# A change to a kernel

A Trainium2 kernel in Tile. Each change is traced through the code before it is run; then its result is given, and at the end why.

## The inputs

The reference program's inputs, by name, type and shape:

~~~text
x: float32 [32, 112, 256]
ctx_1024: float32 [32, 375, 256]
L0_attn_W_qkv: float32 [256, 768]
L0_attn_W_out: float32 [256, 256]
L0_xattn_Wq: float32 [256, 256]
L0_xattn_Wkv: float32 [256, 512]
L0_xattn_Wo: float32 [256, 256]
L0_xattn_rel_bias: float32 [32, 16]
L0_ffn_router_w: float32 [8, 256]
L0_ffn_gate_w: float32 [8, 256, 512]
L0_ffn_gate_b: float32 [8, 512]
L0_ffn_up_w: float32 [8, 256, 512]
L0_ffn_up_b: float32 [8, 512]
L0_ffn_down_w: float32 [8, 512, 256]
L0_ffn_down_b: float32 [8, 256]
~~~

## The kernel

This version passes the check below. Parts that the changes do not touch are left out, as marked.

~~~python
from contextlib import ExitStack
from functools import partial
import numpy as np
import concourse.bass as bass
import concourse.tile as tile
from concourse import mybir
from concourse.masks import make_identity
from concourse._compat import with_exitstack
F32 = mybir.dt.float32
I32 = mybir.dt.int32
AF = mybir.ActivationFunctionType
ALU = mybir.AluOpType
AX = mybir.AxisListType
PSUM = bass.MemoryType.PSUM
DRAM = bass.MemoryType.DRAM
B, S, D = 32, 112, 256
H, DH = 16, 16
K = 375
WINDOW = 64
NBUCKET = 32
E, FF = 8, 512
P = 128
GB = 4
NG = B // GB
GT = GB * S
KC = 125
NKC = K // KC
NC2 = D // P
NFC = FF // P
NREL = S + K - 1
MASKED = -1.0e30
FAR = 3.0e38
EPS = 1e-5
NX = 5
NWARM = 24
LAG = 4
CAP = B * S
EARLY = 6
NFIRST = 10
NPAIR = 14
NHALF = 15
NT = NPAIR + NHALF
NB = 2 * NPAIR + NHALF
TOK = B * S
ROW = D + 1 + E
NONE = E * CAP
IN_ORDER = {mybir.EngineType.PE, mybir.EngineType.DVE, mybir.EngineType.Activation}
FILLS = 28
WROW = NC2 * FF * 2 + NFC * D + 2 * NFC
def _bucket(rel):
    n = abs(rel)
    starts = (12, 16, 23, 32, 46, 64, 91)
    b = n if n < 8 else 8 + sum(n >= s for s in starts)
    return b + (16 if rel > 0 else 0)
def _one_hot_buckets():
    t = np.zeros((NBUCKET, NREL), np.float32)
    for j in range(NREL):
        t[_bucket(K - 1 - j), j] = 1.0
    return t
def _head_parity():
    odd = (np.arange(P) // DH) % 2
    return np.stack([1 - odd, odd], 1).astype(np.float32)
# ... lines 63 to 80 left out
):
    nc = tc.nc
    const = ctx.enter_context(tc.tile_pool(name="const", bufs=1))
    resid = ctx.enter_context(tc.tile_pool(name="resid", bufs=1))
    slots = ctx.enter_context(tc.tile_pool(name="slots", bufs=1, space=DRAM))
    xs = {}
    taken = resid.tile([P, E], F32, name="taken")
    xslots = slots.tile([NONE + 1, ROW], F32, name="xslots")
    def load_x(g):
        xs[g] = resid.tile([S, GB, D], F32, tag="x", name=f"x{g}", bufs=NX)
        nc.sync.dma_start(xs[g], x[g * GB:(g + 1) * GB].rearrange("b s d -> s b d"))
    load_x(0)
    ident = const.tile([P, P], F32, name="ident")
    make_identity(nc, ident)
    par = const.tile([P, 2], F32, name="par")
    nc.sync.dma_start(par, parity)
    loose = {}
    def pool_order():
        traced = nc.cur_bb.bb.instructions
        mark, before_these, these, group = traced[-1], [], [], None
        def queue():
            nonlocal mark, before_these, these, group
            k = len(traced)
            while traced[k - 1] is not mark:
                k -= 1
            mark = traced[-1]
            for ins in traced[k:]:
                if ins.engine != mybir.EngineType.Pool:
                    continue
                own = loose.get(ins.name)
                if own is None or own != group:
                    before_these, these, group = these or before_these, [], own
                these.append(ins)
                for other in before_these:
                    tc.add_manual_dep(
                        ins, other.name,
                        mybir.DependencyInfo(
                            mybir.DependencyClass.NoSync, mybir.DependencyReason.DATA
                        ),
                        reason="order",
                    )
        return queue
    keep = ctx.enter_context(tc.tile_pool(name="keep", bufs=1))
    small = ctx.enter_context(tc.tile_pool(name="small", bufs=3))
    dram = ctx.enter_context(tc.tile_pool(name="dram", bufs=1, space=DRAM))
    ps_sc = ctx.enter_context(tc.tile_pool(name="ps_sc", bufs=4, space=PSUM))
    ps_tr = ctx.enter_context(tc.tile_pool(name="ps_tr", bufs=2, space=PSUM))
    ps_pj = ctx.enter_context(tc.tile_pool(name="ps_pj", bufs=2, space=PSUM))
    def whole(name, shape, pattern, base=0, channel=0):
        i = keep.tile(shape, I32, tag="whole", name=f"{name}_i")
        nc.gpsimd.iota(i, pattern=pattern, base=base, channel_multiplier=channel)
        f = keep.tile(shape, F32, name=name)
        nc.gpsimd.tensor_copy(f, i)
        return f
    def over(v, shape, axis):
        return v.unsqueeze(axis).to_broadcast(shape)
    def row_of(ap):
        return bass.IndirectOffsetOnAxis(ap=ap, axis=0)
    with ExitStack() as att, ExitStack() as own_att:
        wpool = att.enter_context(tc.tile_pool(name="wpool", bufs=1))
        one = att.enter_context(tc.tile_pool(name="one", bufs=1))
        two = att.enter_context(tc.tile_pool(name="two", bufs=2))
        selfp = own_att.enter_context(tc.tile_pool(name="selfp", bufs=1, side="right"))
        def weight(name, ap, n, pool=wpool):
            t = pool.tile([P, NC2, n], F32, tag=name, name=name)
            nc.sync.dma_start(t, ap.rearrange("(c p) n -> p c n", p=P))
            return t
        w_qkv_sb = weight("w_qkv_sb", w_qkv, 3 * D, selfp)
        w_out_sb = weight("w_out_sb", w_out, D, selfp)
        hot = two.tile([NBUCKET, NREL], F32, tag="ct", name="hot")
        nc.sync.dma_start(hot, one_hot)
        rb = wpool.tile([NBUCKET, H], F32, name="rb")
# ... lines 153 to 156 left out
        rw_sb = keep.tile([P, NC2, 32], F32, name="rw_sb")
        db_sb = keep.tile([64, D], F32, name="db_sb")
        gates_sb = keep.tile([S, 2, 2, 32], F32, name="gates_sb")
# ... lines 160 to 166 left out
        neghalf = keep.tile([S, GB], F32, name="neghalf")
        nc.gpsimd.memset(neghalf, -0.5)
        normed = {}
        def first_norm():
            xg = xs[0]
            st = small.tile([S, GB, nc.vector.BN_STATS_DIM], F32, tag="st", name="st_first")
            mv = small.tile([S, GB, nc.vector.BN_AGGR_DIM], F32, tag="mv", name="mv_first")
            rstd = small.tile([S, GB], F32, tag="rstd", name="rstd_first")
            shift = small.tile([S, GB], F32, tag="shift", name="shift_first")
            xn = selfp.tile([S, GB, D], F32, tag="xn", name="xn_first")
# ... lines 177 to 200 left out
        warm = ps_pj.tile([P, P], F32, tag="pj", name="warm")
        for _ in range(NWARM):
            nc.tensor.matmul(warm, ident, ident, start=True, stop=True)
        first_norm()
        wmask = selfp.tile([S, S], F32, name="wmask")
        nc.gpsimd.memset(wmask, 0.0)
        nc.gpsimd.affine_select(
            out=wmask, in_=wmask, compare_op=ALU.is_ge, fill=MASKED,
            base=0, pattern=[[-1, S]], channel_multiplier=1,
        )
        nc.gpsimd.affine_select(
            out=wmask, in_=wmask, compare_op=ALU.is_gt, fill=MASKED,
            base=WINDOW, pattern=[[1, S]], channel_multiplier=-1,
        )
        before = keep.tile([S, E, E], F32, name="before")
        nc.gpsimd.memset(before, 1.0)
        nc.gpsimd.affine_select(
            out=before, in_=before, compare_op=ALU.is_gt, fill=0.0,
            base=0, pattern=[[1, E], [-1, E]], channel_multiplier=0,
        )
        earlier = keep.tile([S, S], F32, name="earlier")
        nc.gpsimd.memset(earlier, 1.0)
        nc.gpsimd.affine_select(
            out=earlier, in_=earlier, compare_op=ALU.is_gt, fill=0.0,
            base=0, pattern=[[1, S]], channel_multiplier=-1,
        )
        ones = keep.tile([S, P], F32, name="ones")
# ... lines 228 to 230 left out
        zeros = wpool.tile([P, ROW], F32, name="zeros")
        nc.gpsimd.memset(zeros, 0.0)
        nc.sync.dma_start(xslots[NONE:NONE + 1, :], zeros[0:1, :])
        for h in range(2):
            nc.sync.dma_start(out[TOK + h * P:TOK + (h + 1) * P, :], zeros[:, :D])
        number = whole("number", [S, B], [[S, B]], channel=1)
        bias = wpool.tile([S, H, K], F32, name="bias")
        def spread_bias():
            vps = ps_pj.tile([P, 512], F32, tag="pj", name="vps")
            nc.tensor.matmul(vps[:H, :NREL], rb, hot, start=True, stop=True)
            by_rel = two.tile([H, NREL], F32, tag="ct", name="by_rel")
            nc.vector.tensor_copy(by_rel, vps[:H, :NREL])
            by_rel_d = dram.tile([H, NREL], F32, name="by_rel_d")
            nc.sync.dma_start(by_rel_d, by_rel)
            nc.sync.dma_start(
                bias,
                bass.AP(
                    tensor=by_rel_d.tensor, offset=by_rel_d.offset,
                    ap=[[1, S], [NREL, H], [1, K]],
                ),
            )
        all_sent, scored = [], {}
        def follow(ins, others, reason):
            for other in others:
                tc.add_manual_dep(
                    ins, other.name,
                    mybir.DependencyInfo(mybir.DependencyClass.Sync, mybir.DependencyReason.DATA),
                    reason=reason,
                )
        def padded(name, rows, n, pool=wpool):
            t = pool.tile([rows, n, H, 2 * DH], F32, name=name)
            nc.gpsimd.memset(t, 0.0)
            nc.gpsimd.memset(t[:, :, :, DH:DH + 1], 1.0)
            return t
        v_self = padded("v_self", S, GB, selfp)
        outs = [one.tile([P, 2, 2, NC2, P], F32, name=f"outs{i}") for i in range(2)]
# ... lines 267 to 270 left out
        def norm(g, n, b2):
            xg = xs[g]
            if b2 == 0:
                normed[g, n] = (
                    small.tile([S, GB, nc.vector.BN_STATS_DIM], F32, tag="st", name=f"st{g}_{n}"),
                    small.tile([S, GB, nc.vector.BN_AGGR_DIM], F32, tag="mv", name=f"mv{g}_{n}"),
# ... lines 277 to 283 left out
            rstd = small.tile([S, GB], F32, tag="rstd", name=f"rstd{g}_{n}")
            shift = small.tile([S, GB], F32, tag="shift", name=f"shift{g}_{n}")
# ... lines 286 to 290 left out
        def scale(g, n, b2):
            if b2 == 0:
                tag, width = ("xr", ROW) if n == 3 else ("xn", D)
                pool = keep if n == 3 else selfp
                xn = pool.tile([S, GB, width], F32, tag=tag, name=f"xn{g}_{n}")
# ... lines 296 to 304 left out
        def norm_t(g, n, c):
            if c == 0:
                normed[g, n].append(keep.tile([P, NC2, GT], F32, tag="xnT", name=f"xnT{g}_{n}"))
            xn, xnT = normed[g, n]
            tp = ps_pj.tile([P, GB, S], F32, tag="pj", name=f"tp{g}_{n}_{c}")
            for b in range(GB):
                nc.tensor.transpose(tp[:, b, :], xn[:, b, c * P:(c + 1) * P], ident[:S, :S])
            nc.scalar.copy(xnT[:, c, :], tp.rearrange("p b s -> p (b s)"))
        def project(ps, w, xT):
            for k in range(NC2):
                nc.tensor.matmul(ps, w[:, k, :], xT[:, k, :], start=(k == 0), stop=(k == NC2 - 1))
        def by_parity(dst, ps, at_once=False):
            nc.scalar.mul(dst[:, 0, :], ps, par[:, 0:1])
            if at_once:
                nc.vector.tensor_scalar(dst[:, 1, :], ps, par[:, 1:2], None, op0=ALU.mult)
            else:
                nc.scalar.mul(dst[:, 1, :], ps, par[:, 1:2])
        def self_q(g, c):
            q = selfp.tile([P, GT], F32, tag=f"q_self{c}", name=f"q_self{g}_{c}")
            ps = ps_pj.tile([P, GT], F32, tag="pj", name=f"qps{g}_{c}")
            project(ps, w_qkv_sb[:, :, c * P:(c + 1) * P], normed[g, 1][1])
            nc.scalar.mul(q, ps, DH ** -0.5)
            self_in[g, c] = [q]
        def self_k(g, c):
            k = selfp.tile([P, 2, GT], F32, tag=f"k_self{c}", name=f"k_self{g}_{c}")
            ps = ps_pj.tile([P, GT], F32, tag="pj", name=f"kps{g}_{c}")
            project(ps, w_qkv_sb[:, :, D + c * P:D + (c + 1) * P], normed[g, 1][1])
            by_parity(k, ps, g == 0)
            self_in[g, c].append(k)
        def heads(v):
            return v.rearrange("q (h d) -> q h d", d=DH)
        def self_v(g, b2):
            xnT = normed[g, 1][1]
            ps = ps_pj.tile([S, 2, D], F32, tag="pj", name=f"vps{g}_{b2}")
# ... lines 339 to 349 left out
        def cross_queries(g, c):
            if c == 0:
                cross_q[g] = two.tile([P, NC2, 2, GT], F32, tag="q_cross", name=f"q_cross{g}")
            ps = ps_pj.tile([P, GT], F32, tag="pj", name=f"q2ps{g}_{c}")
            project(ps, wq_sb[:, :, c * P:(c + 1) * P], normed[g, 2][1])
            by_parity(cross_q[g][:, c], ps, g == 0)
        def load_context(g, b):
            ct = two.tile([P, NC2, K], F32, tag="ct", name=f"ct{g}_{b}")
            nc.sync.dma_start(ct, ctx_t[g * GB + b].rearrange("(c p) k -> p c k", p=P))
            keys[g, b] = [ct]
        def cross_k(g, b, c):
            if c == 0:
                keys[g, b].append(two.tile([P, NC2, K], F32, tag="kT", name=f"kT{g}_{b}"))
            ct, kT = keys[g, b]
            ps = ps_pj.tile([P, K], F32, tag="pj", name=f"k2ps{g}_{b}_{c}")
            project(ps, wkv_sb[:, :, c * P:(c + 1) * P], ct)
            nc.scalar.copy(kT[:, c, :], ps)
        def cross_v(g, b, js):
            ct = keys[g, b][0]
            ps = ps_pj.tile([KC, len(js), D], F32, tag="pj", name=f"v2ps{g}_{b}_{js[0]}")
# ... lines 370 to 379 left out
        def scores(cross, selfs):
            name = "_".join(str(v) for part in (cross or (), *selfs) for v in part)
            w = two.tile([S, 4, K + S], F32, tag="w", name=f"w{name}", bufs=3)
            low = small.tile([S, 3, 4], F32, tag="low", name=f"low{name}")
            at = K if cross else 0
            sc = [ps_sc.tile([S, 512], F32, tag="sc", name=f"sc{name}_{r}") for r in range(4)]
# ... lines 386 to 428 left out
        def weigh(cross, selfs, j, w):
            n = NKC if cross else 0
            if j == 0:
                name = "_".join(str(v) for part in (cross or (), *selfs) for v in part)
                wT = two.tile([KC, NKC + 1, 4, S], F32, tag="wT", name=f"wT{name}", bufs=3)
# ... lines 434 to 440 left out
            tp = ps_tr.tile([KC, 4, S], F32, tag="tr", name=f"{kind}tr{wT.name}_{j}")
# ... lines 442 to 444 left out
        def average(half, cross, own):
            sides = [("c", cross)] * bool(cross) + [("s", own)] * bool(own)
            av = ps_pj.tile(
# ... lines 448 to 470 left out
        def divide(cross, own):
            out_t, n = avs[cross, own], bool(cross) + bool(own)
            by_q = one.tile([P, 2, 2, 8, 2 * DH], F32, tag="by_q", name=f"by_q{len(queries)}")
# ... lines 474 to 478 left out
            tot = small.tile([P, 32], F32, tag="tot_av", name=f"tot_av{len(queries)}")
# ... lines 480 to 485 left out
        def turn(cross, own):
            out_t, by_q, n = avs[cross, own], queries[cross, own], bool(cross) + bool(own)
            for i in range(n):
                nc.vector.transpose(
                    out_t[:, i, 0].rearrange("q c k -> q (c k)"),
                    by_q[:, i, :, :, 0:DH].rearrange("q p m d -> q m p d"),
                )
        def attended(cross, own):
# ... lines 494 to 496 left out
            ps = ps_pj.tile([S, len(sides), D], F32, tag="pj", name=f"ops{name}")
# ... lines 498 to 508 left out
        def logits(g):
            xnT = normed[g, 3][1]
            ps = ps_pj.tile([P, S], F32, tag="pj", name=f"lgps{g}")
            for k in range(NC2):
                for b in range(GB):
                    nc.tensor.matmul(
                        ps[32 * b:32 * b + 32, :], rw_sb[:, k, :], xnT[:, k, b * S:(b + 1) * S],
                        start=(k == 0), stop=(k == NC2 - 1),
                    )
            lT = small.tile([P, S], F32, tag="lT", name=f"lT{g}", bufs=1)
            nc.scalar.copy(lT, ps)
            probs[g] = lT
        def choose(g):
            ps = ps_pj.tile([S, GB, 32], F32, tag="pj", name=f"lg{g}")
            nc.tensor.transpose(ps.rearrange("s b e -> s (b e)"), probs[g], ident)
            lg = ps[:, :, :E]
            top = small.tile([S, GB], F32, tag="top", name=f"top{g}")
            pr = small.tile([S, GB, E], F32, tag="pr", name=f"pr{g}")
            nc.vector.tensor_reduce(top, lg, AX.X, ALU.max)
            nc.vector.tensor_tensor(
                pr, lg, top.unsqueeze(2).to_broadcast([S, GB, E]), op=ALU.subtract
            )
            nc.scalar.activation(pr, pr, AF.Exp)
            probs[g] = [pr]
        def rank(g):
            pr = probs[g][0]
            tot = small.tile([S, GB], F32, tag="tot", name=f"tot{g}")
# ... lines 536 to 542 left out
            gt = small.tile(four, F32, tag="gt", name=f"gt{g}", bufs=1)
            eq = small.tile(four, F32, tag="eq", name=f"eq{g}", bufs=1)
# ... lines 545 to 547 left out
        def front(g):
            pr, gt, eq = probs[g]
            nc.gpsimd.tensor_tensor(
                eq, eq, before.unsqueeze(1).to_broadcast(four), op=ALU.mult
            )
            nc.gpsimd.tensor_tensor(gt, gt, eq, op=ALU.add)
        def gate(g):
            pr, gt, _ = probs.pop(g)
            rank = small.tile([S, GB, E], F32, tag="rank", name=f"rank{g}")
            nc.vector.tensor_reduce(rank, gt, AX.X, ALU.add)
            picks = small.tile([S, 2, GB, E], F32, tag="picks", name=f"picks{g}")
            nc.gpsimd.tensor_scalar(picks[:, 0], rank, 0.5, None, op0=ALU.is_lt)
            nc.gpsimd.tensor_scalar(picks[:, 1], rank, 1.5, None, op0=ALU.is_lt)
            nc.gpsimd.tensor_tensor(pr, pr, picks[:, 1], op=ALU.mult)
            picked[g] = picks
            gates_of[g] = pr
        def weight_gates(g):
            pr = gates_of[g]
            tot2 = small.tile([S, GB], F32, tag="tot", name=f"tot2{g}")
# ... lines 567 to 581 left out
        def count(g):
            count = ps_pj.tile([P, 2, GB * E], F32, tag="pj", name=f"count{g}")
# ... lines 584 to 586 left out
            row = small.tile([S, GB, E], F32, tag="row", name=f"row{g}")
# ... lines 588 to 594 left out
        def address(g):
            row, picks = rows_of[g], picked.pop(g)
            part = small.tile([S, 2, GB, E], F32, tag="part", name=f"part{g}")
            at = small.tile([S, 2, GB], F32, tag="at", name=f"at{g}")
            for k in range(2):
                nc.gpsimd.tensor_tensor(part[:, k], row, picks[:, k], op=ALU.mult)
            nc.gpsimd.tensor_tensor(part[:, 1], part[:, 1], part[:, 0], op=ALU.subtract)
            nc.vector.tensor_reduce(at, part, AX.X, ALU.add)
            to = small.tile([S, 2, GB], I32, tag="to", name=f"to{g}")
            nc.vector.tensor_copy(to, at)
            rows_of[g] = to
        def send(g, b):
            to, xn = rows_of[g], normed[g, 3][0]
            for k in range(2):
                sent = nc.gpsimd.indirect_dma_start(
                    out=xslots, out_offset=bass.IndirectOffsetOnAxis(
                        ap=to[:, k, b:b + 1], axis=0),
                    in_=xn[:, b, :], in_offset=None,
                )
                tc.declare_no_dep(sent.ins, group="sent", reason="rows differ")
                tc.add_to_no_dep_group("sent", sent.ins)
                all_sent.append(sent.ins)
                loose[sent.ins.name] = "sent"
        def blank(i, after):
            n = NONE // FILLS
            part = xslots[i * n:(i + 1) * n, :].rearrange("(p n) d -> p n d", p=P)
            filled = nc.sync.dma_start(part, zeros.unsqueeze(1).to_broadcast([P, n // P, ROW]))
            follow(filled.ins, [scored[after]], "not sooner")
        turned_gates = {}
        def turn_gates(g):
            tp = ps_pj.tile([64, 2, S], F32, tag="pj", name=f"gtp{g}")
            for i in range(2):
                nc.tensor.transpose(
                    tp[:, i, :], gates_sb[:, i].rearrange("s b e -> s (b e)"), ident[:S, :S]
                )
            gT = small.tile([64, 2, S], F32, tag="gT", name=f"gT{g}", bufs=1)
            nc.scalar.copy(gT, tp)
            turned_gates[g] = gT
        def down_bias(g):
            gT = turned_gates.pop(g)
            ps = [ps_pj.tile([S, 2, D], F32, tag="pj", name=f"dbps{g}_{b2}") for b2 in range(2)]
            for i in range(2):
                for b2 in range(2):
                    rows = slice(32 * b2, 32 * b2 + 32)
                    nc.tensor.matmul(
                        ps[b2][:, i, :], gT[rows, i, :], db_sb[rows, :], start=True, stop=True
                    )
            for b2 in range(2):
                half = xs[g][:, 2 * b2:2 * b2 + 2, :]
                nc.vector.tensor_tensor(half, half, ps[b2], op=ALU.add)
            mine = out[g * GT:(g + 1) * GT, :].rearrange("(b s) d -> s b d", s=S)
            nc.sync.dma_start(mine, xs[g])
        pairs, singles = slice(0, 2 * NPAIR), slice(2 * NPAIR, NB)
        edges = whole("edges", [P, E, CAP // P], [[0, E], [P, CAP // P]])
        evens = whole("evens", [P, E, CAP // P // 2], [[0, E], [2, CAP // P // 2]], base=2)
        region = whole("region", [P, E], [[CAP, E]])
        lane = whole("lane", [P, 1], [[0, 1]], channel=1)
        index = [whole("index_p", [P, NPAIR], [[1, NPAIR]])]
        index.append(whole("index_h", [P, NHALF], [[1, NHALF]]))
        slot_at = keep.tile([P, NB], F32, name="slot_at")
        beyond = keep.tile([P, NB], F32, name="beyond")
        for at_blocks, n, m in ((pairs, NPAIR, 2), (singles, NHALF, 1)):
            for t, step, base in ((slot_at, m * P, 0), (beyond, 0, TOK)):
                i = keep.tile([P, n, m], I32, tag="whole", name=f"of{m}_{base}_i")
                nc.gpsimd.iota(
                    i, pattern=[[step, n], [P, m]], base=base, channel_multiplier=1
                )
                nc.gpsimd.tensor_copy(
                    t[:, at_blocks], i.rearrange("p n m -> p (n m)")
                )
        upto = keep.tile([P, E, E], F32, name="upto")
# ... lines 666 to 671 left out
        def tmp(name, shape, tag=None, **kw):
            return keep.tile(shape, F32, tag=tag or name, name=f"{name}{len(plans)}", **kw)
        def marks(v, edges_, op, name):
            n = edges_.shape[-1]
            fills = tmp(f"fills_{name}", [P, E, n], "large")
            out_ = tmp(name, [P, E], bufs=2)
            nc.vector.tensor_tensor(fills, over(v, [P, E, n], 2), edges_, op=op)
            nc.vector.tensor_reduce(out_, fills, AX.X, ALU.add)
            return out_
        def lay_out(which, npair, nhalf, start, have, pairs_of, blocks_of):
# ... lines 682 to 687 left out
            def in_order(k, counts):
                sums = tmp("sums", [P, E, E])
                nc.vector.tensor_tensor(sums, over(counts, [P, E, E], 1), upto, op=ALU.mult)
                nc.vector.tensor_reduce(ends[:, k], sums, AX.X, ALU.add)
                nc.vector.tensor_tensor(begins[:, k], ends[:, k], counts, op=ALU.subtract)
# ... lines 693 to 729 left out
            weigh_i = keep.tile([P, nt], I32, tag="weigh", name=f"weigh{which}", bufs=2)
# ... lines 731 to 759 left out
            rows_i = keep.tile([P, nb], I32, tag="rows_i", name=f"rows_i{which}", bufs=2)
# ... lines 761 to 763 left out
            for k, n, tiles_at, m in kinds:
                at = slice(k * 2 * npair, k * 2 * npair + n * m)
                of = slice(k * 2 * NPAIR, k * 2 * NPAIR + n * m)
                nc.vector.tensor_tensor(aside[:, at], aside[:, at], beyond[:, of], op=ALU.mult)
            plans[which] = weigh_i, rows_i, aside, own, paired
        def first_plan():
            have = tmp("have", [P, E], bufs=2)
            nc.vector.tensor_tensor(have, taken, region, op=ALU.subtract)
            full = marks(have, edges[:, :, 2::2], ALU.is_ge, "pairs_of")
            yield
            yield from lay_out(0, NFIRST, 0, region, have, full, None)
        def later_plan():
            done = plans[0][4]
            start, have = tmp("start", [P, E]), tmp("have", [P, E], bufs=2)
            nc.vector.scalar_tensor_tensor(
                start, done, float(2 * P), region, op0=ALU.mult, op1=ALU.add
            )
            nc.vector.tensor_tensor(have, taken, start, op=ALU.subtract)
            blocks_of = marks(have, edges, ALU.is_gt, "blocks_of")
            pairs_of = marks(blocks_of, evens, ALU.is_ge, "pairs_of")
            yield
            yield from lay_out(1, NPAIR, NHALF, start, have, pairs_of, blocks_of)
        order = [(0, i, 2 * i, 2) for i in range(NFIRST)]
        halves = 0
        for i in range(NPAIR):
            order.append((1, i, 2 * i, 2))
            while halves * NPAIR < (i + 1) * NHALF:
                order.append((1, NPAIR + halves, 2 * NPAIR + halves, 1))
                halves += 1
        pool_of, fetched = {}, {}
        def fetch_weights(k):
            which, i, first, n = order[k]
            weigh_i = plans[which][0]
            early = k < 2
            w = pool_of["early" if early else "wts"].tile(
                [P, WROW], F32, tag="w", name=f"w{k}", bufs=2 if early else 5
            )
            nc.gpsimd.indirect_dma_start(
                out=w, out_offset=None, in_=expert_w, in_offset=row_of(weigh_i[:, i:i + 1])
            )
            fetched[k] = [w]
        def fetch_rows(k):
            which, i, first, n = order[k]
            rows_i = plans[which][1]
            early = k < 2
            xg = pool_of["early" if early else "work"].tile(
                [P, 2, ROW], F32, tag="xg", name=f"xg{k}", bufs=2 if early else 5
            )
            for h in range(n):
                got = nc.gpsimd.indirect_dma_start(
                    out=xg[:, h, :], out_offset=None, in_=xslots,
                    in_offset=row_of(rows_i[:, first + h:first + h + 1]),
                )
                follow(got.ins, all_sent[:2 * B * EARLY // NG] if which == 0 else all_sent, "rows")
            fetched[k].append(xg)
        def fetch(k):
            fetch_weights(k)
            fetch_rows(k)
        def target(k):
            which, i, first, n = order[k]
            aside, own = plans[which][2:4]
            xg, work = fetched[k][1], pool_of["work"]
            to = work.tile([P, 2], I32, tag="to", name=f"to{k}")
            gates = work.tile([P, 2, E], F32, tag="gates", name=f"gates{k}")
            gate = work.tile([P, 2], F32, tag="gate", name=f"gate{k}")
            nc.vector.tensor_tensor(
                to[:, :n], xg[:, :n, D], aside[:, first:first + n], op=ALU.add
            )
            nc.vector.tensor_tensor(
                gates[:, :n], xg[:, :n, D + 1:], over(own[:, i], [P, n, E], 1), op=ALU.mult
            )
            nc.vector.tensor_reduce(gate[:, :n], gates[:, :n], AX.X, ALU.add)
            return to, gate
        def tiles_of(k):
            return pool_of["work" if k else "early"]
        def once(k, n=1):
            return {} if k else {"bufs": n}
        def hidden_of(k):
            return tiles_of(k).tile([P, NFC, 2 * P], F32, tag="hid", name=f"hid{k}", **once(k))
        def turned_in(k):
            n, xg = order[k][3], fetched[k][1]
            tp = ps_tr.tile([P, NC2, 2 * P], F32, tag="tr", name=f"xtp{k}")
            for c in range(NC2):
                for h in range(n):
                    nc.tensor.transpose(
                        tp[:, c, h * P:(h + 1) * P], xg[:, h, c * P:(c + 1) * P], ident
                    )
            xT = tiles_of(k).tile([P, NC2, 2 * P], F32, tag="xT", name=f"xT{k}", **once(k))
            nc.vector.tensor_copy(xT[:, :, :n * P], tp[:, :, :n * P])
            return xT
        def hidden(k, xT, hid, f):
            st, w = order[k][3] * P, fetched[k][0]
            bias_at = 2 * NC2 * FF + NFC * D
            ps = ps_sc.tile([P, 2, 2 * P], F32, tag="sc", name=f"gu{k}_{f}")
            for m in range(2):
                for c in range(NC2):
                    lo = (m * NC2 + c) * FF + f * P
                    nc.tensor.matmul(
                        ps[:, m, :st], w[:, lo:lo + P], xT[:, c, :st],
                        start=(c == 0), stop=(c == NC2 - 1),
                    )
            sil = tiles_of(k).tile([P, 2 * P], F32, tag="sil", name=f"sil{k}_{f}", **once(k, 2))
            nc.scalar.activation(
                sil[:, :st], ps[:, 0, :st], AF.Silu, bias=w[:, bias_at + f:bias_at + f + 1]
            )
            nc.vector.scalar_tensor_tensor(
                hid[:, f, :st], ps[:, 1, :st], w[:, bias_at + NFC + f:bias_at + NFC + f + 1],
                sil[:, :st], op0=ALU.add, op1=ALU.mult,
            )
        def down(k, hid, to, gate):
            n, w = order[k][3], fetched.pop(k)[0]
            py = ps_pj.tile([P, 2, D], F32, tag="pj", name=f"py{k}")
            for h in range(n):
                for f in range(NFC):
                    lo = 2 * NC2 * FF + f * D
                    nc.tensor.matmul(
                        py[:, h, :], hid[:, f, h * P:(h + 1) * P], w[:, lo:lo + D],
                        start=(f == 0), stop=(f == NFC - 1),
                    )
            y = pool_of["work"].tile([P, 2, D], F32, tag="y", name=f"y{k}")
            for h in range(n):
                nc.scalar.mul(y[:, h, :], py[:, h, :], gate[:, h:h + 1])
                added = nc.gpsimd.indirect_dma_start(
                    out=out, out_offset=row_of(to[:, h:h + 1]), in_=y[:, h, :], in_offset=None,
                    compute_op=ALU.add,
                )
                loose[added.ins.name] = k
                if h == 1:
                    tc.declare_no_dep(added.ins, last.ins, reason="tokens of one expert differ")
                last = added
        begun = []
        def begin():
            begun.extend((turned_in(0), hidden_of(0)))
        def go_on(f):
            hidden(0, *begun, f)
        def experts():
            fetch(2)
            pending = None
            for k in range(len(order)):
                if k + 3 < len(order):
                    fetch(k + 3)
                if k:
                    hid = hidden_of(k)
                    for f in range(NFC):
                        hidden(k, xT, hid, f)
                        if f == 1:
                            yield
                else:
                    hid = begun[1]
                    yield
                to, gate = target(k)
                yield
                if k + 1 < len(order):
                    xT = turned_in(k + 1)
                if pending is not None:
                    down(*pending)
                pending = (k, hid, to, gate)
                if k == len(order) - 2:
                    down(*pending)
                    pending = None
            down(*pending)
        steps, averages, items = {}, {}, {}
        def put(slot, fn, *args):
            steps.setdefault(slot, []).append(partial(fn, *args))
        late = {}
        def put_late(slot, fn, *args):
            late.setdefault(slot, []).append(partial(fn, *args))
        def put_norm(norm_at, norm_t_at, g, n, scale_at=None):
            for c in range(NC2):
                put_late(norm_at - 2 + c, norm, g, n, c)
                put(scale_at or norm_at + 1, scale, g, n, c)
                put(norm_t_at, norm_t, g, n, c)
        def put_self_inputs(g, norm_at, norm_t_at, at, v_at, scale_at=None):
            put_norm(norm_at, norm_t_at, g, 1, scale_at)
            for c in range(NC2):
                put(at[c], self_q, g, c)
                put(at[c], self_k, g, c)
                put(v_at[c], self_v, g, c)
        def put_queries(g, norm_at, norm_t_at, q_at):
            put_norm(norm_at, norm_t_at, g, 2)
            for c in range(NC2):
                put(q_at + c, cross_queries, g, c)
        def put_route(g, norm_at, norm_t_at):
            put_norm(norm_at, norm_t_at, g, 3)
            put(norm_t_at + 1, logits, g)
            for i, fn in enumerate((choose, rank, front, gate, weight_gates, count, address)):
                put_late(norm_t_at + 1 + i, fn, g)
            for b in range(GB):
                put(norm_t_at + 8 + b, send, g, b)
            put(norm_t_at + 7, turn_gates, g)
            put(norm_t_at + 9, down_bias, g)
        lead = 20
        slot_of = {}
        def place(slot, kind, *parts):
            cross, selfs = items.get(slot, (None, []))
            if kind == "c":
                cross = parts[0]
            else:
                selfs = list(parts)
            items[slot] = cross, selfs
            for part in parts:
                slot_of[kind, *part] = slot
        base = {g: lead + g * 4 * GB for g in range(NG + 1)}
        for b in range(GB):
            for c in range(NC2):
                for g, first in ((0, 0), (1, 9)):
                    place(first + 2 * b + c, "s", (g, b, 2 * c), (g, b, 2 * c + 1))
            for s in range(4):
                for g in range(NG):
                    place(base[g] + 4 * b + s, "c", (g, b, s))
                for g in range(2, NG):
                    place(base[g - 2] + LAG + 4 * b + s, "s", (g, b, s))
        for half in range(2):
            for kind in "cs":
                for g in range(NG):
                    for b in range(GB):
                        slot = slot_of[kind, g, b, 2 * half + 1] + 3
                        averages.setdefault((slot, half), {})[kind] = g, b
        for (slot, half), sides in averages.items():
            if half == 1:
                both = sides.get("c"), sides.get("s")
                put_late(slot, divide, *both)
                put_late(slot + 1, turn, *both)
                put_late(slot + 2, attended, *both)
        for i in range(FILLS):
            after = divmod(i // 4, GB) + (i % 4,)
            put(slot_of["c", *after], blank, i, after)
        batches = [(g, b) for g in range(NG) for b in range(GB)]
        for i, gb in enumerate(batches):
            prior = [slot_of["c", *batches[i - 1], s] for s in range(4)] if i else [15, 16, 17, 18]
            put(slot_of["c", *batches[i - 2], 1] if i > 1 else 0, load_context, *gb)
            put(prior[1], cross_k, *gb, 0)
            put(prior[2], cross_k, *gb, 1)
            put(prior[3], cross_v, *gb, (0, 1))
            put(slot_of["c", *gb, 0], cross_v, *gb, (2,))
        for c in range(NC2):
            put(-2, norm_t, 0, 1, c)
            for fn in (self_q, self_k):
                put(c - 1, fn, 0, c)
        for c in range(NC2):
            put(c, self_v, 0, c)
        put(-1, spread_bias)
        put_self_inputs(1, 1, 5, (7, 8), (10, 11))
        put_queries(0, 13, 17, 18)
        for g in range(NG):
            if g:
                put_route(g - 1, base[g] + 6, base[g] + 9)
            if g + 1 < NG:
                put_queries(g + 1, base[g] + 10, base[g] + 13, base[g] + 14)
            if g + 2 < NG:
                put_self_inputs(
                    g + 2, base[g] - 2 if g else 9, base[g] + 1, (base[g] + 2, base[g] + LAG),
                    (base[g] + 6, base[g] + 7), base[g] - 1,
                )
            if g >= NX:
                put(base[g - NX + 1] + 22, load_x, g)
        put_route(NG - 1, base[NG] + 5, base[NG] + 8)
        free_self, free_all = base[NG - 1], base[NG] + 5
        plan_at = {base[EARLY + 1] - 1: first_plan, base[NG] + 14: later_plan}
        for k in range(2):
            put(base[EARLY + 1] + 5 + 2 * k, fetch_weights, k)
            put(base[EARLY + 1] + 6 + 2 * k, fetch_rows, k)
        put(base[NG] + 1, begin)
        put(base[NG] + 2, go_on, 0)
        steps[base[NG] + 3].insert(0, partial(go_on, 1))
        put(base[NG] + 3, go_on, 2)
        put_late(base[NG] + 4, go_on, 3)
        made = {}
        with tc.manual_schedule(engines=IN_ORDER):
            queue_pool = pool_order()
            def do(part):
                part()
                queue_pool()
            planning, tiles = iter(()), iter(())
            for slot in range(min(steps), max(steps) + 1):
                if slot == free_self:
                    own_att.close()
                    pool_of["early"] = ctx.enter_context(
                        tc.tile_pool(name="early", side="right", reuse_waits="tile")
                    )
                if slot == free_all:
                    att.close()
                    for name, bufs in (("wts", 5), ("work", 3)):
                        pool_of[name] = ctx.enter_context(
                            tc.tile_pool(name=name, bufs=bufs, reuse_waits="tile")
                        )
                    tiles = experts()
                if slot in plan_at:
                    planning = plan_at[slot]()
                if slot in items:
                    made[slot] = scores(*items[slot])
                parts = []
                if slot - 2 in items:
                    cross, selfs = items[slot - 2]
                    w = made.pop(slot - 2)
                    n = NKC * bool(cross) + len(selfs)
                    parts = [partial(weigh, cross, selfs, j, w) for j in range(n)]
                queue_pool()
                for half in range(2):
                    if sides := averages.get((slot, half)):
                        do(partial(average, half, sides.get("c"), sides.get("s")))
                for part in parts[:2]:
                    do(part)
                rest = parts[2:]
                for fn in steps.get(slot, []):
                    do(fn)
                    if rest:
                        do(rest.pop(0))
                for part in rest:
                    do(part)
                for fn in late.get(slot, []):
                    do(fn)
                next(planning, None)
                next(tiles, None)
                queue_pool()
            for _ in planning:
                next(tiles, None)
                queue_pool()
            for _ in tiles:
                queue_pool()
            queue_pool()
def kernel(**inputs):
    import concourse.bacc as _bacc
    from concourse.bass_utils import run_bass_kernel_spmd as _run
    a = {k: np.asarray(v) for k, v in inputs.items()}
    def rows(w):
        n = w.shape[-1]
        return w.reshape(E, -1, P, n).transpose(0, 2, 1, 3).reshape(E * P, -1)
    expert_w = np.concatenate([
        rows(a["L0_ffn_gate_w"]), rows(a["L0_ffn_up_w"]), rows(a["L0_ffn_down_w"]),
# ... lines 1094 to 1112 left out
    for name, v in feeds:
        v = np.ascontiguousarray(v)
        arrays[f"in_{name}_dram"] = v
        args.append(
            nc.dram_tensor(
# ... lines 1118 to 1120 left out
    args.append(nc.dram_tensor("out_0_dram", (TOK + 2 * P, D), F32, kind="ExternalOutput").ap())
# ... lines 1122 to 1126 left out
~~~

## The check

Each version is built for the chip and then run in the instruction-level simulator with its race detector on. The run must end, and the outputs must be finite and agree with the reference within bounds. A version can fail by a data race, a semaphore race, a deadlock, NaN or inf, wrong values, a read of memory that it has not written, or a refusal by the build. The simulator fills memory that was never written with NaN and refuses most reads of bytes that still belong to an earlier tile. Tile gives a tile its slot at its first write; tiles of one tag take their slots in the order in which the code first writes them, while other ready work may be reordered; a deadlock over slots is found when the kernel is built. The race detector takes semaphore waits and drains, with what follows from them, as order. Queue order serves between TensorE's matmuls and transposes, except in the row-tile case below; on another engine it does not order a compute instruction's write after an earlier compute instruction's read, whatever the distance. It also counts as data races, when nothing orders them, two engines on one PSUM bank and 32-partition quadrant, reads included; two matmuls from different row tiles of one tiling mode into one bank and quadrant; and two Pool instructions in which different Q7 cores both read or both write the same 16 partitions, the cores being counted from each operand's start partition. A wait on an engine's compute instruction covers its earlier compute instructions. Most reads of SBUF or PSUM bytes last written under another tensor's name are refused, padding included.

## Change 1, to the kernel above

~~~diff
--- before.py
+++ after.py
@@ -136,10 +136,11 @@
         return v.unsqueeze(axis).to_broadcast(shape)
     def row_of(ap):
         return bass.IndirectOffsetOnAxis(ap=ap, axis=0)
-    with ExitStack() as att, ExitStack() as own_att:
+    with ExitStack() as att, ExitStack() as own_att, ExitStack() as scoring:
         wpool = att.enter_context(tc.tile_pool(name="wpool", bufs=1))
         one = att.enter_context(tc.tile_pool(name="one", bufs=1))
         two = att.enter_context(tc.tile_pool(name="two", bufs=2))
+        biasp = scoring.enter_context(tc.tile_pool(name="biasp", bufs=1))
         selfp = own_att.enter_context(tc.tile_pool(name="selfp", bufs=1, side="right"))
         def weight(name, ap, n, pool=wpool):
             t = pool.tile([P, NC2, n], F32, tag=name, name=name)
@@ -234,7 +235,7 @@
         for h in range(2):
             nc.sync.dma_start(out[TOK + h * P:TOK + (h + 1) * P, :], zeros[:, :D])
         number = whole("number", [S, B], [[S, B]], channel=1)
-        bias = wpool.tile([S, H, K], F32, name="bias")
+        bias = biasp.tile([S, H, K], F32, name="bias")
         def spread_bias():
             vps = ps_pj.tile([P, 512], F32, tag="pj", name="vps")
             nc.tensor.matmul(vps[:H, :NREL], rb, hot, start=True, stop=True)
@@ -632,7 +633,7 @@
             turned_gates[g] = gT
         def down_bias(g):
             gT = turned_gates.pop(g)
-            ps = [ps_pj.tile([S, 2, D], F32, tag="pj", name=f"dbps{g}_{b2}") for b2 in range(2)]
+            ps = [ps_sc.tile([S, 2, D], F32, tag="sc", name=f"dbps{g}_{b2}") for b2 in range(2)]
             for i in range(2):
                 for b2 in range(2):
                     rows = slice(32 * b2, 32 * b2 + 32)
@@ -794,9 +795,9 @@
         def fetch_weights(k):
             which, i, first, n = order[k]
             weigh_i = plans[which][0]
-            early = k < 2
-            w = pool_of["early" if early else "wts"].tile(
-                [P, WROW], F32, tag="w", name=f"w{k}", bufs=2 if early else 5
+            bufs = {0: 2, 1: 2, 2: 1}.get(k, 5)
+            w = pool_of[{0: "early", 1: "early", 2: "mid"}.get(k, "wts")].tile(
+                [P, WROW], F32, tag="w", name=f"w{k}", bufs=bufs
             )
             nc.gpsimd.indirect_dma_start(
                 out=w, out_offset=None, in_=expert_w, in_offset=row_of(weigh_i[:, i:i + 1])
@@ -805,9 +806,9 @@
         def fetch_rows(k):
             which, i, first, n = order[k]
             rows_i = plans[which][1]
-            early = k < 2
-            xg = pool_of["early" if early else "work"].tile(
-                [P, 2, ROW], F32, tag="xg", name=f"xg{k}", bufs=2 if early else 5
+            bufs = {0: 2, 1: 2, 2: 1}.get(k, 5)
+            xg = pool_of[{0: "early", 1: "early", 2: "mid"}.get(k, "work")].tile(
+                [P, 2, ROW], F32, tag="xg", name=f"xg{k}", bufs=bufs
             )
             for h in range(n):
                 got = nc.gpsimd.indirect_dma_start(
@@ -834,12 +835,13 @@
             )
             nc.vector.tensor_reduce(gate[:, :n], gates[:, :n], AX.X, ALU.add)
             return to, gate
-        def tiles_of(k):
-            return pool_of["work" if k else "early"]
-        def once(k, n=1):
-            return {} if k else {"bufs": n}
+        def tile_of(k, shape, tag, bufs=1):
+            if k < 2:
+                at = "early" if k == 0 or tag == "sil" else "mid"
+                return pool_of[at].tile(shape, F32, tag=tag, name=f"{tag}{k}", bufs=bufs)
+            return pool_of["work"].tile(shape, F32, tag=tag, name=f"{tag}{k}")
         def hidden_of(k):
-            return tiles_of(k).tile([P, NFC, 2 * P], F32, tag="hid", name=f"hid{k}", **once(k))
+            return tile_of(k, [P, NFC, 2 * P], "hid")
         def turned_in(k):
             n, xg = order[k][3], fetched[k][1]
             tp = ps_tr.tile([P, NC2, 2 * P], F32, tag="tr", name=f"xtp{k}")
@@ -848,12 +850,11 @@
                     nc.tensor.transpose(
                         tp[:, c, h * P:(h + 1) * P], xg[:, h, c * P:(c + 1) * P], ident
                     )
-            xT = tiles_of(k).tile([P, NC2, 2 * P], F32, tag="xT", name=f"xT{k}", **once(k))
+            xT = tile_of(k, [P, NC2, 2 * P], "xT")
             nc.vector.tensor_copy(xT[:, :, :n * P], tp[:, :, :n * P])
             return xT
-        def hidden(k, xT, hid, f):
+        def products(k, xT, f):
             st, w = order[k][3] * P, fetched[k][0]
-            bias_at = 2 * NC2 * FF + NFC * D
             ps = ps_sc.tile([P, 2, 2 * P], F32, tag="sc", name=f"gu{k}_{f}")
             for m in range(2):
                 for c in range(NC2):
@@ -862,7 +863,11 @@
                         ps[:, m, :st], w[:, lo:lo + P], xT[:, c, :st],
                         start=(c == 0), stop=(c == NC2 - 1),
                     )
-            sil = tiles_of(k).tile([P, 2 * P], F32, tag="sil", name=f"sil{k}_{f}", **once(k, 2))
+            return ps
+        def units(k, ps, hid, f):
+            st, w = order[k][3] * P, fetched[k][0]
+            bias_at = 2 * NC2 * FF + NFC * D
+            sil = tile_of(k, [P, 2 * P], "sil", 2)
             nc.scalar.activation(
                 sil[:, :st], ps[:, 0, :st], AF.Silu, bias=w[:, bias_at + f:bias_at + f + 1]
             )
@@ -870,6 +875,8 @@
                 hid[:, f, :st], ps[:, 1, :st], w[:, bias_at + NFC + f:bias_at + NFC + f + 1],
                 sil[:, :st], op0=ALU.add, op1=ALU.mult,
             )
+        def hidden(k, xT, hid, f):
+            units(k, products(k, xT, f), hid, f)
         def down(k, hid, to, gate):
             n, w = order[k][3], fetched.pop(k)[0]
             py = ps_pj.tile([P, 2, D], F32, tag="pj", name=f"py{k}")
@@ -891,26 +898,29 @@
                 if h == 1:
                     tc.declare_no_dep(added.ins, last.ins, reason="tokens of one expert differ")
                 last = added
-        begun = []
-        def begin():
-            begun.extend((turned_in(0), hidden_of(0)))
-        def go_on(f):
-            hidden(0, *begun, f)
+        begun, made_of = {}, {}
+        def begin(k):
+            begun[k] = turned_in(k)
+            made_of[k] = hidden_of(k) if k < 2 else None
+        def go_on(k, f):
+            hidden(k, begun[k], made_of[k], f)
+        ahead = []
+        def multiply(f):
+            ahead.append((0, products(0, begun[0], f), made_of[0], f))
+        def unite():
+            units(*ahead.pop(0))
+        def end(k):
+            down(k, made_of[k], *target(k))
         def experts():
-            fetch(2)
-            pending = None
-            for k in range(len(order)):
+            pending, xT = None, begun[2]
+            for k in range(2, len(order)):
                 if k + 3 < len(order):
                     fetch(k + 3)
-                if k:
-                    hid = hidden_of(k)
-                    for f in range(NFC):
-                        hidden(k, xT, hid, f)
-                        if f == 1:
-                            yield
-                else:
-                    hid = begun[1]
-                    yield
+                hid = hidden_of(k)
+                for f in range(NFC):
+                    hidden(k, xT, hid, f)
+                    if f < NFC - 1:
+                        yield
                 to, gate = target(k)
                 yield
                 if k + 1 < len(order):
@@ -921,6 +931,7 @@
                 if k == len(order) - 2:
                     down(*pending)
                     pending = None
+                yield
             down(*pending)
         steps, averages, items = {}, {}, {}
         def put(slot, fn, *args):
@@ -943,15 +954,15 @@
             put_norm(norm_at, norm_t_at, g, 2)
             for c in range(NC2):
                 put(q_at + c, cross_queries, g, c)
-        def put_route(g, norm_at, norm_t_at):
+        def put_route(g, norm_at, norm_t_at, turn_at, down_at, send_at):
             put_norm(norm_at, norm_t_at, g, 3)
             put(norm_t_at + 1, logits, g)
             for i, fn in enumerate((choose, rank, front, gate, weight_gates, count, address)):
-                put_late(norm_t_at + 1 + i, fn, g)
+                put_late(norm_t_at + 2 + i, fn, g)
             for b in range(GB):
-                put(norm_t_at + 8 + b, send, g, b)
-            put(norm_t_at + 7, turn_gates, g)
-            put(norm_t_at + 9, down_bias, g)
+                put(send_at[b], send, g, b)
+            put(turn_at, turn_gates, g)
+            put(down_at, down_bias, g)
         lead = 20
         slot_of = {}
         def place(slot, kind, *parts):
@@ -1007,7 +1018,12 @@
         put_queries(0, 13, 17, 18)
         for g in range(NG):
             if g:
-                put_route(g - 1, base[g] + 6, base[g] + 9)
+                at, last_one = base[g], g == NG - 1
+                put_route(
+                    g - 1, at + 6, at + 9, at + (19 if last_one else 17),
+                    at + (23 if last_one else 19),
+                    [at + i for i in range(18, 22)],
+                )
             if g + 1 < NG:
                 put_queries(g + 1, base[g] + 10, base[g] + 13, base[g] + 14)
             if g + 2 < NG:
@@ -1017,17 +1033,36 @@
                 )
             if g >= NX:
                 put(base[g - NX + 1] + 22, load_x, g)
-        put_route(NG - 1, base[NG] + 5, base[NG] + 8)
-        free_self, free_all = base[NG - 1], base[NG] + 5
-        plan_at = {base[EARLY + 1] - 1: first_plan, base[NG] + 14: later_plan}
-        for k in range(2):
-            put(base[EARLY + 1] + 5 + 2 * k, fetch_weights, k)
-            put(base[EARLY + 1] + 6 + 2 * k, fetch_rows, k)
-        put(base[NG] + 1, begin)
-        put(base[NG] + 2, go_on, 0)
-        steps[base[NG] + 3].insert(0, partial(go_on, 1))
-        put(base[NG] + 3, go_on, 2)
-        put_late(base[NG] + 4, go_on, 3)
+        end_at = base[NG]
+        put_route(
+            NG - 1, end_at + 5, end_at + 8, end_at + 16, end_at + 18,
+            [end_at + i for i in range(17, 21)],
+        )
+        free_self, free_all = base[NG - 1], end_at + 5
+        plan_at = {base[EARLY + 1]: first_plan, end_at + 15: later_plan}
+        for k, w_at, rows_at in (
+            (0, base[EARLY + 1] + 6, base[EARLY + 1] + 7),
+            (1, base[EARLY + 1] + 8, base[EARLY + 1] + 9),
+            (2, end_at, end_at + 1), (3, end_at + 5, end_at + 7), (4, end_at + 8, end_at + 10),
+        ):
+            put(w_at, fetch_weights, k)
+            put(rows_at, fetch_rows, k)
+        put_late(end_at - 1, begin, 0)
+        for f in range(2):
+            put_late(end_at, multiply, f)
+        for f in range(2):
+            put_late(end_at + 1, unite)
+        put_late(end_at + 1, go_on, 0, 2)
+        put(end_at + 2, go_on, 0, 3)
+        put_late(end_at + 2, begin, 1)
+        put(end_at + 3, go_on, 1, 0)
+        put(end_at + 4, go_on, 1, 1)
+        put(end_at + 5, go_on, 1, 2)
+        put(end_at + 5, end, 0)
+        put(end_at + 6, go_on, 1, 3)
+        put(end_at + 7, begin, 2)
+        put(end_at + 8, end, 1)
+        tiles_from = end_at + 8
         made = {}
         with tc.manual_schedule(engines=IN_ORDER):
             queue_pool = pool_order()
@@ -1041,12 +1076,18 @@
                     pool_of["early"] = ctx.enter_context(
                         tc.tile_pool(name="early", side="right", reuse_waits="tile")
                     )
+                if slot == end_at:
+                    scoring.close()
+                    pool_of["mid"] = ctx.enter_context(
+                        tc.tile_pool(name="mid", side="right", reuse_waits="tile")
+                    )
                 if slot == free_all:
                     att.close()
                     for name, bufs in (("wts", 5), ("work", 3)):
                         pool_of[name] = ctx.enter_context(
                             tc.tile_pool(name=name, bufs=bufs, reuse_waits="tile")
                         )
+                if slot == tiles_from:
                     tiles = experts()
                 if slot in plan_at:
                     planning = plan_at[slot]()
@@ -1074,7 +1115,8 @@
                 for fn in late.get(slot, []):
                     do(fn)
                 next(planning, None)
-                next(tiles, None)
+                for _ in range(1 + slot % 2):
+                    next(tiles, None)
                 queue_pool()
             for _ in planning:
                 next(tiles, None)
~~~

### Trace

1. The diff, hunk by hunk.
 - A `scoring` stack and pool `biasp` are added on the left, above `two`.
 - `bias` [112,16,375] moves from `wpool` to `biasp`.
 - `dbps` moves from tag `pj` (2 banks) to `sc` (4 banks).
 - `fetch_weights` and `fetch_rows` place tile 2 in pool `mid`, bufs 1.
 - `tile_of` replaces `tiles_of` and `once`. For k=1, `hid` and `xT` go to `mid` and `sil` to `early`.
 - `hidden` splits into `products` and `units`.
 - `begin`, `go_on`, `multiply`, `unite` and `end` run tiles 0 and 1 by slots. `experts` starts at k=2 with five yields per tile.
 - `put_route` takes explicit slots, and its late steps move one later.
 - The tail table is rewritten, `mid` opens at `end_at`, and odd slots advance `tiles` twice.

2. Slot numbers: `base[g]` = 20+16g, so `base[7]`=132 and `end_at`=148. Pool `early` opens at 132, `mid` at 148, and `wts` and `work` at 153.

3. Is `bias` still needed when `scoring.close()` runs at 148? Cross items sit at `base[g] + 4 * b + s`, the last at 132+15=147. The last self item is at 100+4+15=119. The slot loop closes the pool before anything at 148, and the last `scores` call is at 147. Weighing at 148 and 149 uses `w`. The body of `scores` is partly left out, but no printed line reads `bias` later. Pools `wpool`, `one`, `two` stay open beneath `biasp`, so stack order holds. Closed.

4. Space. `WROW` = 2048+1024+8 = 3080 floats = 12320 B; one `xg` is 2·265·4 = 2120 B.
 - `mid`: 12320+2120+4096+2048 = 20584 B. `bias` gives back 16·375·4 = 24000 B, so slots 148 to 152 shrink.
 - From 153 `mid` stays beside `wts` and `work`. `wts` 61600; `work` is `xg` 10600, `hid` 12288, `xT` 6144, `sil` 3072, `y` 6144, small tiles about 240 = 38488; `early` is 24640+4240+4096+2048+2048 = 37072. With `mid`: 157744 B.
 - The passing code held, beside the same `early`, `two` at 6000+14336+6000+23376+21504 = 71216, `one` at 12288 at least, and `bias`, `zeros`, `rb` at 25124. These with `early` make 145700. The weight `wkv_sb`, the cross output weight and the two padded cross values are created on lines left out; they are 4096+2048+2·6144 = 18432, giving 164132.
 The new tail is thus no larger than a peak that already built, as far as the printed use shows. Pools `keep`, `small` and `resid` are common to both.

5. Does `dbps` in `sc` deadlock against `scores` or `gu`? For g=0 `down_bias` is at 36+19=55, where `scores` has just written four `sc` tiles. `scores` returns only `w`, so its banks are drained by instructions ahead of `down_bias` (body partly unseen). The two `dbps` tiles are read by the `tensor_tensor` in the same function, before the next `scores`. Row tiles 0 and 32 write `ps[0]` and `ps[1]`, separate banks, as the Trainium skill's PSUM page demands of different row tiles. The VectorE add takes one PSUM input. No cycle.

6. `multiply` holds two `sc` banks from late 148 until `unite` late 149. Other users between? No scores run at 148 or later, `down_bias(5)` is at 116+19=135 and `down_bias(6)` at 132+23=155. At 149 both `unite` calls precede `go_on(0,2)`, so at most two of four banks are held.

7. Routing order. With `norm_t_at`=`at+9`, `choose` is late at +11, `count` at +16, `address` at +17, and sends are at +18 to +21. Group 5: count at 132, sends at 134 to 137. `first_plan` advances first at the end of 132, after the late list, so `taken` holds groups 0 to 5. `fetch_rows(0)` at 139 takes `all_sent[:48]`, six groups of 8 sends, all present. Six plan steps (132 to 137) precede `fetch_weights(0)` at 138, the same count as before (131 to 136, then 137).

8. Can the shifted sends lose `xr`, which has one buffer? Group 6 sends at 150 to 153; `scale(7,3)` writes at 154. For group 0 sends end at 57 and the next `scale` is at 59. `gates_sb` for group 6 is turned at 151 and rewritten at 162. `gT`, bufs 1, is read at 155 and rewritten at 164. `x0` is finished at 55, and `load_x(5)` comes at 36+22=58. All hold.

9. Tail by hand. `begin(0)` late 147 reads rows fetched at 139. `begin(1)` late 150 uses `mid`, open since 148, and rows fetched at 141. Weights 2 go out at 148, rows 2 at 149, `begin(2)` at 155 into `work`. `end(0)` at 153 follows `go_on(0,3)` at 150 and the opening of `work`. `end(1)` at 156 follows `go_on(1,3)` at 154. `experts` is made at 156 and first advanced after that slot's steps, so `begun[2]` exists; `hidden_of(2)` is called inside it.

10. Fetch order is unusual: at 156 `fetch_weights(4)` then `fetch(5)`, at 158 `fetch_rows(4)`. Is `fetched[4]` complete before use? Advances are one at 156, two at 157, one at 158, two at 159. `turned_in(3)` comes at 159, with rows 3 fetched at 155; `turned_in(4)` comes five advances later. `xg` writes run 3, 5, 4, 6, 7, 8: `xg8` is fetched at iteration 5, after tile 3's target, and `xg9` at iteration 6, after tile 5's. `w8` needs `down(3)`, issued in iteration 4. Pool never waits on work traced after it.

11. Later plan. `count(7)` is late at 163, and `later_plan` steps at the end of 163. It gets six steps through 168, the last slot. `fetch(10)` occurs at the 26th advance; 19 have happened by 168, so `plans[1]` and all 64 sends exist, given the step count met in step 7.

12. Does `down_bias(6)` at 155 overwrite additions from `end(0)` at 153? Tiles 0 to 9 hold only full pairs of groups 0 to 5, while that plain store covers group 6 rows. The last store for those groups is `down_bias(5)` at 135. Both accesses name `out`, and the indirect add spans it, so Tile sets a semaphore between them; the Trainium skill's DMA page makes a completion semaphore the ordering for such writes.

13. `tile_of` names all four `sil` tiles of k=0 `sil0`. Does reuse of a name matter? Each still gets its own `tile()` and slot, with bufs 2 in `early`, and each is written by `activation` over `:st` before the product reads `:st`. Releases follow the tile. `hid` and `xT` of k=1 are fully written at st=256, both pairs.

14. `mid` bytes: the first writes are weights 2 and rows 2, whole for n=2, and `xT1`, `hid1`. The pool has `reuse_waits="tile"`, so the readers of `bias` are waited for. Its instructions are earlier in order, so the wait ends.

15. Weighing: no fault was followed to an end. The riskiest new access is the weight fetch into `mid` over the closed `bias`; the placement of `scoring.close()` after the last `scores` at 147, with the reuse waits, closes it. Residual risk lies in the space left in the tail and in unseen lines. The forecast is that it passes.

Verdict before the run: it passes the check (chance of passing: 80 in 100).

### Result

The version passed the check. It also gave the right result on a Trainium2 chip.

## Why change 1 passed

A near version deadlocked:

~~~text
DeadlockException: Deadlock detected!
Tile xn7_3_12030 (needed by I-12031, InstActivation from kernel.py::300) is waiting for a slot of tag 'xr' of pool 'keep' (bufs=1); all of that tag's slots are held by xn6_3_11246.
If the tiles on a line above must be live at the same time, raise bufs= for their tag or give some of them another tag.
  line 1164, in kernel: with tile.TileContext(nc) as tc:
~~~

From that version to this one:

~~~diff
--- before.py
+++ after.py
@@ -1023,5 +1023,5 @@
                     g - 1, at + 6, at + 9, at + (19 if last_one else 17),
                     at + (23 if last_one else 19),
-                    [at + i for i in ((18, 19, 22, 25) if last_one else (18, 19, 20, 21))],
+                    [at + i for i in range(18, 22)],
                 )
             if g + 1 < NG:
~~~

The narrowest place is the single `xr` buffer: `pool = keep if n == 3 else selfp`, with bufs=1 in `keep`. Group 6's `xn` is read by `send` through `in_=xn[:, b, :]`. Group 7's tile is first written by `scale`, put at `norm_at+1` = 153+1 = 154.

This version sends group 6 at `[at + i for i in range(18, 22)]`. With `at` = 132 that gives 150, 151, 152, 153, all before 154. Every reader of `xn6_3` thus comes earlier than the write that needs its slot.

The near version used `(18, 19, 22, 25)` for the last loop trip: 150, 151, 154, 157. The send at 154 was queued before `scale`, since its `put_route` call comes first; the send at 157 came after it. The message matches: `xn7_3_12030` waits for a slot of `xr` held by `xn6_3_11246`, and the waiter is an `InstActivation`.

Activation is in `IN_ORDER`, so later Activation work waits too. Likely the ring closes through `end(1)` at 156: its `nc.scalar.mul` waits behind the blocked instruction, its Pool scatter waits on that, and `pool_order` holds the send at 157 behind the scatter. The message does not name this part.

The deciding rule, from the message and the code: with one slot, the last reader must not wait, through data or through the order fixed by `manual_schedule` and `pool_order`, on the next tile's first write or on work behind it.

The trace in hindsight. Step 8 decided it: "Group 6 sends at 150 to 153; `scale(7,3)` writes at 154" recounts exactly and names the place where the near version deadlocked. Step 15 ranked the fetch into `mid` as riskiest; the near run shows a real failure at `xr`, while no run shown tests `mid`'s wait separately. Step 4's cross weights and padded values, step 7's six plan steps (relied on again in step 11), and the bodies of `scores` and `weight_gates` in steps 3, 5 and 8 rested on left-out lines. The pass settles, for this build, the doubt about tail space and the slot order of `xg` and `w`.

To carry over. When a change moves the readers of a tile whose tag has one buffer, compute the slot of the last reader and the slot of the next tile's first write, for the last group as well as the regular ones.
